# A change to a kernel

A Trainium2 kernel in raw Bass. Each change is traced through the code before it is run; then its result is given, and at the end why.

## The inputs

The reference program's inputs, by name, type and shape:

~~~text
x: float32 [8, 64, 256]
ctx_1024: float32 [8, 1601, 256]
L0_xattn_W_kv: float32 [256, 512]
L0_xattn_W_q: float32 [256, 256]
L0_xattn_W_proj: float32 [256, 256]
L0_xattn_b_proj: float32 [256]
L0_attn_Wq: float32 [256, 256]
L0_attn_bq: float32 [256]
L0_attn_Wk: float32 [256, 256]
L0_attn_bk: float32 [256]
L0_attn_Wv: float32 [256, 256]
L0_attn_bv: float32 [256]
L0_attn_Wo: float32 [256, 256]
L0_attn_bo: float32 [256]
L0_attn_layerscale: float32 [256]
L0_ffn_Wg: float32 [256, 1]
L0_ffn_Wq: float32 [256, 256]
L0_ffn_Wk: float32 [256, 256]
L0_ffn_Wv: float32 [256, 256]
L0_ffn_Wo: float32 [256, 256]
~~~

## The kernel

This version passes the check below. Parts that the changes do not touch are left out, as marked.

~~~python
import math
from contextlib import ExitStack
import concourse.bass as bass
from concourse import mybir
import numpy as np
LAG = 3
AHEAD = 4
K_AT = [0, 1, 2, 3]
AHEAD_AT = [23, 24, 25, 25]
A_AT = [6 + k // 2 for k in range(32)]
V_AT = [(2, 2), (3, 3), (4, 4), (5, 5), (6, 6)] + [(k, k + 1) for k in range(7, 23, 2)]
Q_AT, M_AT, T_AT = 2, 22, 24
CTX_AT = [6, 6, 12, 18]
LATE_FIRST = True
LO_AT = [0, 1, 2, 3, 4, 5, 9, 13, 17, 21, 23, 24, 25]
def schedule(now=True, prepare=True, ahead=True, first=False):
    chunks = [(mh, c) for mh in range(2) for c in range(4)]
    steps, split = [], []
    def project(s):
        split.append(("D",) + s)
        return [s]
    def rests():
        out, split[:] = list(split), []
        return out
    for c in chunks[:AHEAD] if first else []:
        steps += project(("K",) + c + (False,)) + rests()
    for i in range(26):
        late = rests()
        units = [("A", u) for u, at in enumerate(A_AT) if at == i] if prepare else []
        if now:
            steps.append(("S", i))
            if i > 0:
                steps.append(("R", i - 1))
        if prepare:
            steps += [("Q",)] if i == Q_AT else []
            steps += [("M",)] if i == M_AT else []
            for k, at in enumerate(K_AT):
                if at == i:
                    steps += project(("K",) + chunks[AHEAD + k] + (False,))
            if LATE_FIRST:
                steps += late
                late = []
            for kt, at in enumerate(V_AT):
                if i in at:
                    steps += [("W", kt)] if at[0] == i else []
                    if at[1] == i:
                        steps += late + project(("V", kt))
                        late = []
            steps += units[:len(units) // 2]
        steps += late
        for k, at in enumerate(AHEAD_AT):
            if ahead and at == i:
                steps += project(("K",) + chunks[k] + (True,))
        if now and i >= LAG:
            steps.append(("P", i - LAG))
        steps += units[len(units) // 2:]
        if prepare:
            steps += [("T",)] if i == T_AT else []
    if now:
        steps.append(("R", 25))
        for i in range(26 - LAG, 26):
            steps += [("P", i)] + rests()
        steps.append(("E",))
    steps += rests()
    return steps
def perceiver_layer(nc, x, ctxT, w_kv, w_q, w_proj, vecs, w_attn, w_ffn, consts, out):
    f32, f16, bf16 = mybir.dt.float32, mybir.dt.float16, mybir.dt.bfloat16
    ALU, ACT, AX = mybir.AluOpType, mybir.ActivationFunctionType, mybir.AxisListType
    B, NQ, D = 8, 64, 256
    NK = ctxT.shape[3]
    H, DH = 16, 16
    HP = H // 2
    KT = -(-NK // 128)
    HALVES = 2 * KT
    EDGE = [0, 401, 801, 1201, 1601]
    UW = 401
    UNITS = 4 * HP
    PJ_USES = 8 + KT
    NT = 4
    WS = 64.0
    MS_PAIR = float(np.full(2, 4096.0, np.float16).view(np.float32)[0])
    MS = 4096.0
    EXP_SCALE = DH ** -0.5 / (WS * WS)
    EXP_SHIFT = 8.0
    DVE_LO = LO_AT
    POOL_LO = HALVES - len(DVE_LO)
    KD = 12
    EPS = 1e-5
    def knum(kt):
        return min(128, NK - 128 * kt)
    ctx = ExitStack()
    with ctx:
        def sb(name, shape, dt=f32):
            return ctx.enter_context(nc.sbuf_tensor(name, shape, dt))
        def sem(name):
            return ctx.enter_context(nc.semaphore(name))
        KsF = [sb(f"k_stack{i}", [128, HP * NK], f16) for i in range(2)]
        Ks = [k[:, :].rearrange("p (g k) -> p g k", g=HP) for k in KsF]
        ctx32 = [sb(f"ctx{i}", [128, 2, NK]) for i in range(2)]
        ctx_loF = [sb(f"ctx_lo{i}", [128, 2 * NK], f16) for i in range(2)]
        ctx_lo = [c[:, :].rearrange("p (c k) -> p c k", c=2) for c in ctx_loF]
# ... lines 102 to 107 left out
        Qall = sb("q_stack_all", [128, HP, 2, B * NQ], f16)
# ... lines 109 to 112 left out
        CN = sb("consts_sb", [128, consts.shape[1]])
# ... lines 114 to 119 left out
        qmask = CN[:, 394:396]
# ... lines 121 to 131 left out
        rstd = sb("rstd", [128, 2 * NT])
        half = sb("minus_half", [128, 2 * NT])
        vec = sb("vectors", [128, 7, D])
        b_proj, b_q, b_k, b_v, b_o, lscale, w_gate = (vec[:, i, :] for i in range(7))
        w_projs = sb("w_proj_sb", [128, 2, D])
        wa = sb("w_attn_sb", [128, 2, 4 * D])
        wf = sb("w_ffn_sb", [128, 2, 4 * D])
# ... lines 139 to 155 left out
        wq3 = words(KsF[1], 1024, [2, HP, 3 * 32])
        wq32 = words(KsF[1], 2560, [2, D])
        xn = words(KsF[1], 3072, [NT, D])
        xnT = words(KsF[1], 4096, [2, NT * 128])
        OT = words(KsF[0], 0, [2, B, NQ])
# ... lines 161 to 222 left out
        def done_by(stem, k):
            return reader(f"{stem}{k}")
        def use_bank(name):
            return ring[uses.index(name) % 8]
        bank = [ctx.enter_context(nc.psum_tensor(f"bank{i}", [128, 512], f32)) for i in range(2)]
        acc2 = ctx.enter_context(nc.psum_tensor("acc_banks", [128, 2, 512], f32))
        ab2 = ctx.enter_context(nc.psum_tensor("max_banks", [128, 2, 512], f32))
        pjb = [ctx.enter_context(nc.psum_tensor(f"pj{i}", [128, 512], f32)) for i in range(2)]
        ring = [bank[0][:, :], bank[1][:, :], acc2[:, 0, :], acc2[:, 1, :], ab2[:, 0, :], ab2[:, 1, :],
                pjb[0][:, :], pjb[1][:, :]]
        ld_const, ld_x, ld_wkv, ld_wq = sem("ld_const"), sem("ld_x"), sem("ld_wkv"), sem("ld_wq")
        ctx_ld = [sem(f"ctx_loaded{i}") for i in range(2)]
        clo_ready, wh_ready, wl_ready = sem("clo_ready"), sem("wh_ready"), sem("wl_ready")
        fills, wq3_ready, xb_ready = sem("fills"), sem("wq3_ready"), sem("xb_ready")
        ln_step, ln_rstd, xn_ready = sem("ln_step"), sem("ln_rstd"), sem("xn_ready")
        id16_ready, xnT_ps, xnT_ready = sem("id16_ready"), sem("xnT_ps"), sem("xnT_ready")
        q_ps, qh_ready, ql_ready = sem("q_ps"), sem("qh_ready"), sem("ql_ready")
        pj_ready, hi_done, pj_free = sem("pj_ready"), sem("hi_done"), sem("pj_free")
# ... lines 241 to 247 left out
        bank_free = [sem(f"bank_free{i}") for i in range(8)]
        ld_vec, ld_tw, x1_free = sem("ld_vec"), sem("ld_tail_weights"), sem("x1_free")
        ot_ready, x1_ready, x1b_ready = sem("ot_ready"), sem("x1_ready"), sem("x1b_ready")
        ve_ready, rstd_ready, xln_ready = sem("var_eps_ready"), sem("rstd_ready"), sem("xln_ready")
        xT_act, xT_dve, qkn_ready, v2_ready = sem("xT_act"), sem("xT_dve"), sem("qkn_ready"), sem("v2_ready")
        qkT_act, qkT_dve, sg_ready, aT_ready = sem("qkT_act"), sem("qkT_dve"), sem("sg_ready"), sem("aT_ready")
        aT_zero, oT_act, oT_dve, x2_ready = sem("aT_zero"), sem("oT_act"), sem("oT_dve"), sem("x2_ready")
        logit_ready, ge_ready, diag_ready = sem("logit_ready"), sem("ge_ready"), sem("diag_ready")
        q3_ready, kblk_act, kblk_dve = sem("q3_ready"), sem("kblk_act"), sem("kblk_dve")
        v3hi_ready, v3_ready, v3_ones = sem("v3hi_ready"), sem("v3_ready"), sem("v3_ones")
        s3_max, s3_sub, p3_ready = sem("s3_max"), sem("s3_sub"), sem("p3_ready")
        pT_ready, pTlo_ready, vlo3_ready, o3_ready = sem("pT_ready"), sem("pTlo_ready"), sem("vlo3_ready"), sem("o3_ready")
        zT_act, zT_dve, res_ready, stored = sem("zT_act"), sem("zT_dve"), sem("res_ready"), sem("stored")
        dve_step = sem("dve_step")
        steady, first = schedule(), schedule(now=False, first=True)
        before_last, last_phase = schedule(ahead=False), schedule(prepare=False, ahead=False)
        def walk(engine, step):
            def run(steps, b, n, j):
                for s in steps:
                    ahead = s[-1] is True
                    step(s[:4] if s[0] == "D" else s[:3], b, n + 1 if ahead else n, j, j if ahead else 1 - j)
            run(first, -1, 0, 1)
            with engine.Fori(0, 3) as t:
                for j in range(2):
                    run(steady, 2 * t + j, 2 * t + j + 1, j)
            run(before_last, 6, 7, 0)
            run(last_phase, 7, None, 1)
        pj_order = [q[:3] for q in first if q[0] in "KV" and q[-1] is not True]
        def pj_of(s, n, nb):
            idx = pj_order.index(s)
            return PJ_USES * n + idx, pjb[(PJ_USES * nb + idx) % 2]
        def probs_rest(eng, b, i, j, done):
            kn, g = knum(i // 2), (HALVES * j + i) % 4
            eng.wait_ge(exp_done, HALVES * b + i + 3)
            eng.tensor_tensor(out=Plo[0:kn, g, :], in0=P32[0:kn, g, :],
                              in1=P32[0:kn, g, :].bitcast(bf16)[:, 1::2], op=ALU.subtract).then_inc(done, 1)
        block = ctx.enter_context(nc.Block())
        @block.sync
        def _(sp):
            sp.dma_start(x_sb[:, :, :], x.rearrange("(t p) d -> p t d", p=128)).then_inc(ld_x, 16)
            sp.dma_start(CN[:, :], consts).then_inc(ld_const, 16)
            sp.dma_start(wkv32[:, :, :], w_kv.rearrange("(c p) n -> p c n", p=128)).then_inc(ld_wkv, 16)
            sp.dma_start(ctx32[0][:, :, :], ctxT[0].rearrange("c p k -> p c k")).then_inc(ctx_ld[0], 16)
            sp.dma_start(ctx32[1][:, :, :], ctxT[1].rearrange("c p k -> p c k")).then_inc(ctx_ld[1], 16)
            def key_operand(b, n, nb, mh):
                sp.wait_ge(pj_free, PJ_USES * n + pj_order.index(("K", mh, 3)) + 3)
                for g in range(4):
                    part = slice(32 * g, 32 * g + 32)
                    for row, src in ((0, Kh), (32, Kl), (64, Kh)):
                        sp.dma_start(Ks[nb][row:row + 32, 4 * mh + g, :],
                                     src[part, mh, :]).then_inc(ks_ready[mh], 16)
            def phase(b, n, nb, load):
                if load:
                    source = sp.snap(b + 2)
                    sp.wait_ge(pj_ready, PJ_USES * (b + 1))
                    sp.dma_start(ctx32[1 - nb][:, :, :],
                                 ctxT[bass.ds(source, 1)].rearrange("o c p k -> p (o c) k")).then_inc(ctx_ld[1 - nb], 16)
                for mh in range(2):
                    key_operand(b, n, nb, mh)
            phase(-1, 0, 0, False)
            with sp.Fori(0, 3) as t:
                for j in range(2):
                    phase(2 * t + j, 2 * t + j + 1, 1 - j, True)
            phase(6, 7, 1, False)
            out_rows = out.rearrange("(t p) d -> t p d", p=128)
            for t in range(NT):
                sp.wait_ge(res_ready, t + 1)
                sp.dma_start(out_rows[t], res[:, t, :]).then_inc(stored, 16)
            sp.wait_ge(stored, 16 * NT)
        @block.gpsimd
        def _(pool):
            for i in range(2):
                pool.memset(Vs[i][:, :, :, 32:33], WS).then_inc(fills, 1)
            pool.memset(epsc[:, :], EPS).then_inc(fills, 1)
            pool.memset(half[:, :], -0.5).then_inc(fills, 1)
            pool.wait_ge(fills, 4)
            pool.memset(KsF[0][96:98, :].bitcast(f32), MS_PAIR).then_inc(fills, 1)
            pool.wait_ge(fills, 5)
            pool.wait_ge(ln_step, 3)
            pool.tensor_tensor(out=rstd[:, 0:NT], in0=rstd[:, 0:NT], in1=half[:, 0:NT], op=ALU.pow).then_inc(ln_rstd, 1)
            for n in range(2):
                pool.wait_ge(ctx_ld[n], 16)
                for c in range(2):
                    pool.tensor_tensor(out=ctx_lo[n][:, c, :], in0=ctx32[n][:, c, :],
                                       in1=ctx32[n][:, c, :].bitcast(bf16)[:, 1::2], op=ALU.subtract)\
                        .then_inc(clo_ready, 2)
                if n == 0:
                    pool.wait_ge(ql_ready, 2 * HP)
                    pool.wait_ge(clo_ready, 4)
                    pool.memset(KsF[1][96:98, :].bitcast(f32), MS_PAIR).then_inc(fills, 1)
                    pool.wait_ge(fills, 6)
            def phase(b, j, load):
                pieces = [(c, a) for c in range(2) for a in (0, 1)] if load else []
                for i in range(HALVES):
                    for _ in range(CTX_AT.count(i) if pieces else 0):
                        if len(pieces) == 4:
                            pool.wait_ge(ctx_ld[j], 8 * b + 32 if j == 0 else 8 * b + 24)
                        c, a = pieces.pop(0)
                        cols = slice(EDGE[2 * a], EDGE[2 * a + 2])
                        pool.tensor_tensor(out=ctx_lo[j][:, c, cols], in0=ctx32[j][:, c, cols],
                                           in1=ctx32[j][:, c, :].bitcast(bf16)[:, 2 * cols.start + 1:2 * cols.stop:2],
                                           op=ALU.subtract).then_inc(clo_ready, 1)
                    if i not in DVE_LO:
                        probs_rest(pool, b, i, j, lo_pool)
# ... lines 352 to 355 left out
            phase(7, 1, False)
            pool.wait_ge(ld_vec, 16)
            pool.wait_ge(xn_ready, NT)
            for t in range(NT):
# ... lines 360 to 362 left out
            for b in range(B):
                pool.tensor_copy(v3[b][:, :, 32:34], hm2.unsqueeze(1).to_broadcast([128, 8, 2])).then_inc(v3_ones, 1)
            pool.tensor_tensor(out=vec[:, 4, :], in0=b_o, in1=lscale, op=ALU.mult).then_inc(x1_free, 1)
            for k, w in enumerate((NT, 2 * NT, NT)):
                pool.wait_ge(ve_ready, k + 1)
                pool.tensor_tensor(out=rstd[:, 0:w], in0=rstd[:, 0:w], in1=half[:, 0:w], op=ALU.pow)\
                    .then_inc(rstd_ready, 1)
                if k == 0:
                    pool.wait_ge(x1_free, 1)
                    pool.wait_ge(x1_ready, NT)
                    for t in range(NT):
                        pool.tensor_tensor(out=x1b[:, t, :], in0=x1[:, t, :], in1=vec[:, 4, :], op=ALU.add)\
                            .then_inc(x1b_ready, 1)
            for t in range(NT):
                pool.wait_ge(s3_max, t + 1)
                pool.tensor_tensor(out=s3[t], in0=s3[t], in1=max3x[t][:, :].unsqueeze(2).to_broadcast([128, H, NQ]),
                                   op=ALU.subtract).then_inc(s3_sub, 1)
        @block.scalar
        def _(act):
            act.dma_start(wq32[:, :, :], w_q.rearrange("(c p) n -> p c n", p=128)).then_inc(ld_wq, 16)
            act.dma_start(vec[:, :, :], vecs).then_inc(ld_vec, 16)
            act.dma_start(w_projs[:, :, :], w_proj.rearrange("h p n -> p h n")).then_inc(ld_tw, 16)
            act.dma_start(wa[:, :, :], w_attn.rearrange("(c p) n -> p c n", p=128)).then_inc(ld_tw, 16)
            act.dma_start(wf[:, :, :], w_ffn.rearrange("(c p) n -> p c n", p=128)).then_inc(ld_tw, 16)
            act.sem_inc(exp_done, 2)
            act.wait_ge(ld_const, 16)
            act.activation(ident16[:, :], ident, ACT.Copy).then_inc(id16_ready, 1)
            act.wait_ge(ld_wq, 16)
            for r in range(3):
                act.activation(wq3[:, :, :, 32 * r:32 * r + 32],
                               wq32[:, :, :].rearrange("p c (g n) -> p c g n", g=HP), ACT.Copy).then_inc(wq3_ready, 1)
            act.wait_ge(ld_wkv, 16)
            act.activation(Wkv[:, :, :], wkv32[:, :, :], ACT.Copy, scale=WS).then_inc(wh_ready, 1)
            for c in range(2):
                act.wait_ge(xnT_ps, c + 1)
                act.activation(xnT[:, c, :], ring[2 + c], ACT.Copy).then_inc(xnT_ready, 1)
            for g in range(HP):
                act.wait_ge(q_ps, g + 1)
                for h2 in range(2):
                    act.activation(Qall[0:96, g, h2, :], ring[g][0:96, :], ACT.Copy, scale=qmask[0:96, h2:h2 + 1])\
                        .then_inc(qh_ready, 1)
            def step(s, b, n, j, nb):
                if s[0] == "S":
                    i = s[1]
                    kn, g = knum(i // 2), (HALVES * j + i) % 4
                    act.wait_ge(st_ready, HALVES * b + i + 1)
                    act.wait_ge(pv_done, HALVES * b + i + 1)
                    act.activation(P32[0:kn, g, :], bank[i % 2][0:kn, :], ACT.Exp, bias=EXP_SHIFT,
                                   scale=EXP_SCALE).then_inc(exp_done, 1)
                elif s[0] == "K":
                    mh, c = s[1:]
                    p, pj = pj_of(s, n, nb)
                    if (mh, c) == (0, 0) and not (isinstance(n, int) and n == 0):
                        for half_of_heads in range(2):
                            act.wait_ge(ks_ready[half_of_heads], 16 * KD * n)
                    act.wait_ge(pj_ready, p + 1)
                    act.activation(Kh[:, mh, EDGE[c]:EDGE[c + 1]], pj[:, 0:EDGE[c + 1] - EDGE[c]], ACT.Copy)\
                        .then_inc(hi_done, 1)
                elif s[0] == "V":
                    kt = s[1]
                    p, pj = pj_of(s, n, nb)
                    kn = knum(kt)
                    if kt == 0 and not (isinstance(n, int) and n == 0):
                        act.wait_ge(pv_done, HALVES * b + 4)
                    act.wait_ge(pj_ready, p + 1)
                    act.activation(Vs[nb][0:kn, kt, :, 0:32],
                                   pj[0:kn, 0:D].rearrange("p (g n) -> p g n", g=HP), ACT.Copy)\
                        .then_inc(hi_done, 1)
                elif s[0] == "Q":
                    if not (isinstance(n, int) and n == 0):
                        act.wait_ge(st_ready, HALVES * b + 1)
                    else:
                        act.wait_ge(ql_ready, 2 * HP)
                    act.activation(Qcur[nb][0:96, :, :, :], Qall[0:96, :, :, bass.ds(n * NQ, NQ)], ACT.Copy)\
                        .then_inc(qcur_ready, 1)
                elif s[0] == "T":
                    act.wait_ge(mt_ready, n + 1)
                    act.activation(Qcur[nb][96:98, :, :, :].rearrange("p g h q -> p (g h q)"),
                                   ab2[96:98, :, :].rearrange("p a n -> p (a n)"), ACT.Copy)\
                        .then_inc(m_rows, 1)
                elif s[0] == "E":
                    act.wait_ge(pv_done, HALVES * (b + 1) + 4)
                    act.activation(vlo_part[:, :, :].rearrange("p (a g) n -> p a g n", a=2),
                                   acc2[:, :, 0:260].rearrange("p a (g n) -> p a g n", g=4)[:, :, :, 33:65],
                                   ACT.Copy).then_inc(vlo_copied, 1)
            walk(act, step)
            def taken(name):
                act.wait_ge(tail_ps, uses.index(name) + 1)
            def gone(ins, name):
                return ins.then_inc(bank_free[uses.index(name) % 8], 1)
            for k in range(2):
                taken(f"ot{k}")
# ... lines 455 to 462 left out
            for b2 in range(2):
                rows = slice(64 * b2, 64 * b2 + 64)
                last = act.activation(sg[rows, :, :],
                                      use_bank("s2")[rows, :].rearrange("p (t s) -> p t s", t=NT)[:, :, rows],
                                      ACT.Exp, scale=-1.0 / 16.0, bias=math.log(NQ)).then_inc(sg_ready, 1)
            taken("oT0")
            gone(act.activation(oT[:, 0, :], use_bank("oT0"), ACT.Copy), "oT0")
            taken("yT0")
            gone(act.activation(xT[:, 0, :], use_bank("yT0"), ACT.Copy), "yT0")
            act.wait_ge(logit_ready, 1)
            act.activation(gsm[:, 1, :], gsm[:, 0, :], ACT.Exp, scale=-1.0).then_inc(ge_ready, 1)
            for c in range(2):
                taken(f"q3_{c}")
# ... lines 476 to 487 left out
            for what, t in ffn_order:
                if what == "s":
                    act.wait_ge(s3_sub, t + 1)
                    act.activation(s3[t], s3[t], ACT.Exp, scale=DH ** -0.5).then_inc(p3_ready, 1)
                else:
                    for c in range(2):
# ... lines 494 to 504 left out
            taken("zT0")
            gone(act.activation(o3T[:, 0, :], use_bank("zT0"), ACT.Copy), "zT0")
        @block.vector
        def _(dve):
# ... lines 509 to 511 left out
            dve.wait_ge(ld_x, 16)
            for t in range(NT):
                last = dve.bn_stats(stats[:, t, :], x_sb[:, t, :])
            last.then_inc(ln_step, 1)
            dve.wait_ge(ln_step, 1)
            for t in range(NT):
                last = dve.bn_aggr(mv[:, t, :], stats[:, t, :])
            last.then_inc(ln_step, 1)
            dve.wait_ge(ln_step, 2)
            dve.wait_ge(fills, 5)
            dve.tensor_tensor(out=rstd[:, 0:NT], in0=mv[:, 0:NT, 1], in1=epsc[:, 0:NT], op=ALU.add)\
                .then_inc(ln_step, 1)
            dve.wait_ge(ln_rstd, 1)
            for t in range(NT):
                dve.tensor_scalar(xn[:, t, :], x_sb[:, t, :], mv[:, t, 0:1], rstd[:, t:t + 1],
                                  ALU.subtract, ALU.mult).then_inc(xn_ready, 1)
            dve.wait_ge(wh_ready, 1)
            dve.scalar_tensor_tensor(out=Wkv_lo[:, :, :], in0=wkv32[:, :, :], scalar=WS, in1=Wkv[:, :, :],
                                     op0=ALU.mult, op1=ALU.subtract).then_inc(wl_ready, 1)
            for g in range(HP):
                dve.wait_ge(qh_ready, 2 * g + 2)
                for h2 in range(2):
                    dve.scalar_tensor_tensor(out=Qall[64:96, g, h2, :], in0=ring[g][64:96, :],
                                             scalar=qmask[64:96, h2:h2 + 1], in1=Qall[64:96, g, h2, :],
                                             op0=ALU.mult, op1=ALU.subtract).then_inc(ql_ready, 1)
            def step(s, b, n, j, nb):
                if s[0] == "R":
                    if s[1] in DVE_LO:
                        probs_rest(dve, b, s[1], j, lo_dve)
                elif s[0] == "D":
                    s = s[1:]
                    p, pj = pj_of(s, n, nb)
                    dve.wait_ge(hi_done, p + 1)
                    if s[0] == "K":
                        mh, c = s[1:]
                        cols = slice(EDGE[c], EDGE[c + 1])
                        dve.tensor_tensor(out=Kl[:, mh, cols], in0=pj[:, 0:EDGE[c + 1] - EDGE[c]],
                                          in1=Kh[:, mh, cols], op=ALU.subtract).then_inc(pj_free, 1)
                    else:
                        kt, kn = s[1], knum(s[1])
                        V = Vs[nb]
                        dve.tensor_tensor(out=V[0:kn, kt, :, 33:65],
                                          in0=pj[0:kn, 0:D].rearrange("p (g n) -> p g n", g=HP),
                                          in1=V[0:kn, kt, :, 0:32], op=ALU.subtract).then_inc(pj_free, 1)
                elif s[0] == "A":
                    u = s[1]
                    dve.wait_ge(a_ready, UNITS * n + u + 1)
                    dve.tensor_reduce(m2[:, u // 4, u % 4:u % 4 + 1], ab2[:, u % 2, 0:UW], AX.X, ALU.max)\
                        .then_inc(a_free, 1)
                elif s[0] == "M":
                    dve.wait_ge(a_free, UNITS * (n + 1) + 2)
                    dve.tensor_reduce(mneg[:, :], m2[:, :, :], AX.X, ALU.max, negate=True).then_inc(mm_step, 1)
                    dve.wait_ge(mm_step, 2 * n + 1)
                    dve.tensor_scalar(mm[:, :, 0], mneg[:, :], 1.0 / MS, None, ALU.mult).then_inc(mm_step, 1)
                    dve.wait_ge(mm_step, 2 * n + 2)
                    dve.scalar_tensor_tensor(out=mm[:, :, 1], in0=mneg[:, :], scalar=1.0 / MS, in1=mm[:, :, 0],
                                             op0=ALU.mult, op1=ALU.subtract).then_inc(mm_ready, 1)
                elif s[0] == "E":
                    dve.wait_ge(vlo_copied, b + 1)
                    av = acc2[:, :, 0:260].rearrange("p a (g n) -> p a g n", g=4)
                    for h2 in range(2):
                        rows, cols = slice(64 * h2, 64 * h2 + 64), slice(16 * h2, 16 * h2 + 16)
                        dve.tensor_tensor(out=osum[rows, :, :].rearrange("p (a g) n -> p a g n", a=2),
                                          in0=av[rows, :, :, cols],
                                          in1=vlo_part[rows, :, cols].rearrange("p (a g) n -> p a g n", a=2),
                                          op=ALU.add).then_inc(epi_step, 1)
                    dve.reciprocal(rsum[:, :].rearrange("p (a g) -> p a g", a=2), av[:, :, :, 32])\
                        .then_inc(acc_free, 1)
                    dve.wait_ge(acc_free, b + 2)
                    dve.wait_ge(epi_step, 2 * b + 2)
                    dve.tensor_tensor(out=attn_out[:, bass.ds(b, 1), :].rearrange("p o (g n) -> p (o g) n", g=HP),
                                      in0=osum[:, :, :],
                                      in1=rsum[:, :].unsqueeze(2).to_broadcast([128, HP, DH]),
                                      op=ALU.mult).then_inc(attn_ready, 1)
            walk(dve, step)
            chain = [0]
            def link(ins):
                chain[0] += 1
                ins.then_inc(dve_step, 1)
                dve.wait_ge(dve_step, chain[0])
            def taken(name):
                dve.wait_ge(tail_ps, uses.index(name) + 1)
            def gone(ins, name):
                return ins.then_inc(bank_free[uses.index(name) % 8], 1)
            norms = [0]
            def norm(src, w, dst, done):
# ... lines 598 to 659 left out
            def rows_of(v):
                return v.unsqueeze(2).to_broadcast([128, NT, NQ])
            def cols_of(m):
                return m.unsqueeze(1).to_broadcast([128, NT, NQ])
# ... lines 664 to 666 left out
            for h in range(8):
                dve.tensor_scalar(kblk[1][:, h, :], use_bank("k3_1"),
                                  hmask[:, h:h + 1], None, ALU.mult).then_inc(kblk_dve, 1)
            taken("gate")
            G = use_bank("gate")[:, 0:NT * NQ].rearrange("p (t n) -> p t n", t=NT)
# ... lines 672 to 682 left out
            for b in range(B):
                src = use_bank(f"v3_{b}")[:, 0:D].rearrange("p (g n) -> p g n", g=8)
                dve.wait_ge(v3hi_ready, 2 * b + 2)
                for h2 in range(2):
                    cols = slice(16 * h2, 16 * h2 + 16)
                    dve.scalar_tensor_tensor(out=v3[b][:, :, 34 + 16 * h2:50 + 16 * h2], in0=src[:, :, cols],
                                             scalar=hm2[:, h2:h2 + 1], in1=v3[b][:, :, cols],
                                             op0=ALU.mult, op1=ALU.subtract).then_inc(v3_ready, 1)
            taken("sel")
            link(dve.tensor_scalar(negm, use_bank("sel")[:, 0:NT * NQ].rearrange("p (t n) -> p t n", t=NT),
                                   1e30, -1e30, ALU.mult, ALU.add))
            for what, t in ffn_order:
# ... lines 695 to 701 left out
                else:
                    for c in range(2):
                        dve.wait_ge(pT_ready, 2 * t + c + 1)
                        part = pT[t][:, 4 * c:4 * c + 4, :]
                        dve.tensor_tensor(out=pT_lo[t][:, 4 * c:4 * c + 4, :], in0=part,
                                          in1=part.bitcast(bf16)[:, :, 1::2], op=ALU.subtract).then_inc(pTlo_ready, 1)
                    for c in range(2):
                        dve.wait_ge(vlo3_ready, 2 * t + c + 1)
# ... lines 710 to 712 left out
                        dve.tensor_tensor(out=o3[:, t, 128 * c:128 * c + 128].rearrange("p (g n) -> p g n", g=8),
                                          in0=o3s[:, :, :].rearrange("p g (h n) -> p (g h) n", h=2),
                                          in1=o3r[:, :, :].rearrange("p g h -> p (g h)").unsqueeze(2)
                                          .to_broadcast([128, 8, DH]),
                                          op=ALU.mult).then_inc(o3_ready, 1)
            taken("zT1")
            dve.tensor_copy(o3T[:, 1, :], use_bank("zT1")).then_inc(zT_dve, 1)
            for t in range(NT):
                taken(f"out_{t}")
                dve.scalar_tensor_tensor(out=res[:, t, :], in0=use_bank(f"out_{t}")[:, 0:D], scalar=gsm[:, 6, t:t + 1],
                                         in1=x2[:, t, :], op0=ALU.mult, op1=ALU.add).then_inc(res_ready, 1)
        @block.tensor
        def _(pe):
            pe.sem_inc(pv_done, 4)
            pe.wait_ge(ld_const, 16)
            for c in range(2):
                for t in range(NT):
                    pe.wait_ge(xn_ready, t + 1)
                    last = pe.transpose(ring[2 + c][:, 128 * t:128 * t + 128], xn[:, t, 128 * c:128 * c + 128],
                                        ident)
                last.then_inc(xnT_ps, 1)
            pe.wait_ge(xnT_ready, 2)
            pe.wait_ge(wq3_ready, 3)
            for g in range(HP):
                for c in range(2):
                    last = pe.matmul(ring[g][0:96, :], wq3[:, c, g, :],
                                     xnT[:, c, :], start=(c == 0), stop=(c == 1))
                last.then_inc(q_ps, 1)
            pe.wait_ge(ql_ready, 2 * HP)
            pe.wait_ge(wl_ready, 1)
            pe.wait_ge(fills, 5)
            pe.wait_ge(id16_ready, 1)
            def hi(nb, c, a, w):
                return ctx32[nb][:, c, :].bitcast(bf16)[:, 2 * a + 1:2 * (a + w):2]
            def step(s, b, n, j, nb):
                if s[0] == "S":
                    i = s[1]
                    kt, kn = i // 2, knum(i // 2)
                    if i == 0:
                        pe.wait_ge(m_rows, b + 1)
                    pe.wait_ge(exp_done, HALVES * b + i + 1)
                    for q in range(4):
                        g = 4 * (i % 2) + q
                        last = pe.matmul(bank[i % 2][0:kn, 128 * q:128 * q + 128],
                                         Ks[j][0:98, g, 128 * kt:128 * kt + kn],
                                         Qcur[j][0:98, g, :, :].rearrange("p h q -> p (h q)"),
                                         start=True, stop=True)
                    last.then_inc(st_ready, 1)
                elif s[0] == "P":
                    i = s[1]
                    kt, kn, r = i // 2, knum(i // 2), (HALVES * j + i) % 4
# ... lines 764 to 766 left out
                    if i in DVE_LO:
                        pe.wait_ge(lo_dve, len(DVE_LO) * b + DVE_LO.index(i) + 1)
                    else:
                        pool_lo = [q for q in range(HALVES) if q not in DVE_LO]
                        pe.wait_ge(lo_pool, len(pool_lo) * b + pool_lo.index(i) + 1)
                    for q in range(4):
                        g = 4 * (i % 2) + q
                        o = acc2[:, i % 2, 65 * q:65 * q + 65]
                        pe.matmul(o, P32[0:kn, r, 128 * q:128 * q + 128].bitcast(bf16)[:, 1::2],
                                  Vs[j][0:kn, kt, g, :], start=(kt == 0 and q == 0), stop=False,
                                  skip_group_check=True)
                        last = pe.matmul(o[:, 0:33], Plo[0:kn, r, 128 * q:128 * q + 128],
                                         Vs[j][0:kn, kt, g, 0:33], start=False, stop=(kt == KT - 1),
                                         skip_group_check=True)
                    last.then_inc(pv_done, 1)
                elif s[0] in "KVW":
                    p, pj = pj_of(("V", s[1]) if s[0] == "W" else s, n, nb)
                    if s == ("K", 0, 0):
                        pe.wait_ge(clo_ready, 4 * n + 4)
                    if s[0] != "V":
                        pe.wait_ge(pj_free, p + 1)
                    if s[0] == "K":
                        mh, c = s[1:]
                        a, w = EDGE[c], EDGE[c + 1] - EDGE[c]
                        mcol = slice(128 * mh, 128 * mh + 128)
                        todo = [(pj[:, 0:w], W[:, ch, mcol], m(nb, ch, a, w))
                                for ch in range(2)
                                for W, m in ((Wkv, hi), (Wkv_lo, hi),
                                             (Wkv, lambda nb, ch, a, w: ctx_lo[nb][:, ch, a:a + w]))]
                    else:
                        kt, kn = s[1], knum(s[1])
                        a = 128 * kt
                        todo = [(pj[0:kn, 0:D], m, W[:, ch, D:2 * D])
                                for ch in (range(1) if s[0] == "W" else range(1, 2))
                                for m, W in ((hi(nb, ch, a, kn), Wkv), (hi(nb, ch, a, kn), Wkv_lo),
                                             (ctx_lo[nb][:, ch, a:a + kn], Wkv))]
                    for k, (o, l, r) in enumerate(todo):
                        last = pe.matmul(o, l, r, start=(k == 0 and s[0] != "V"),
                                         stop=(k == len(todo) - 1 and s[0] != "W"))
                    if s[0] != "W":
                        last.then_inc(pj_ready, 1)
                elif s[0] == "A":
                    u = s[1]
                    g, a = u // 4, 400 * (u % 4)
                    if u == 0:
                        pe.wait_ge(qcur_ready, n + 1)
                    if u % (UNITS // 2) == 0:
                        pe.wait_ge(ks_ready[2 * u // UNITS], 16 * KD * (n + 1))
                    pe.wait_ge(a_free, UNITS * n + u + 1)
                    pe.matmul(ab2[:, u % 2, 0:UW], Qcur[nb][0:96, g, :, :].rearrange("p h q -> p (h q)"),
                              Ks[nb][0:96, g, a:a + UW], start=True, stop=True).then_inc(a_ready, 1)
                elif s[0] == "T":
                    pe.wait_ge(mm_ready, n + 1)
                    for g in range(HP):
                        last = pe.matmul(ab2[96:98, g // 4, 128 * (g % 4):128 * (g % 4) + 128], mm[:, g, :],
                                         ident16[:, :], start=(g % 4 == 0), stop=(g % 4 == 3),
                                         skip_group_check=True)
                    last.then_inc(mt_ready, 1)
            walk(pe, step)
            def begin(name):
                k = uses.index(name)
                if k >= 8:
                    wait_for, count = reader(uses[k - 8])
                    pe.wait_ge(wait_for, count)
                return use_bank(name)
            def finish(ins):
                ins.then_inc(tail_ps, 1)
            def transposed(name, src, w=NT):
                o = begin(name)
                for t in range(w):
                    last = pe.transpose(o[:, 128 * t:128 * t + 128], src(t), ident)
                finish(last)
            def product(o, pairs):
                for k, (l, r) in enumerate(pairs):
                    last = pe.matmul(o, l, r, start=(k == 0), stop=(k == len(pairs) - 1))
                return last
# ... lines 843 to 846 left out
            for k in range(2):
                pe.wait_ge(*done_by("ot", k))
            pe.wait_ge(ld_tw, 48)
            for t in range(NT):
                finish(product(begin(f"x1_{t}")[:, 0:D],
# ... lines 852 to 943 left out
def host_constants():
    import numpy as np
    p = np.arange(128)[:, None]
    c = np.arange(128)[None, :]
    parts = [p == c, p // 64 == c // 64, p % 64 == c[:, :64], c[:, :64] < p % 64, p // 16 == c[:, :8],
             64.0 * (p // 64 == c[:, :2]), 64.0 * ((p % 32) // 16 == c[:, :2])]
    return np.concatenate([np.asarray(m, np.float32) for m in parts], axis=1)
def kernel(**inputs):
# ... lines 952 to 955 left out
    B, NQ, D = a["x"].shape
    NK = a["ctx_1024"].shape[1]
    w_proj = a["L0_xattn_W_proj"].reshape(8, 2, 16, D).transpose(1, 0, 2, 3).reshape(2, 128, D)
# ... lines 959 to 973 left out
    args = [nc.dram_tensor(k, v.shape, mybir.dt.from_np(v.dtype), kind="ExternalInput").ap() for k, v in arrays.items()]
    out = nc.dram_tensor("out", (B * NQ, D), mybir.dt.float32, kind="ExternalOutput").ap()
# ... lines 976 to 979 left out
~~~

## The check

Each version is built for the chip and then run in the instruction-level simulator with its race detector on. The run must end, and the outputs must be finite and agree with the reference within bounds. A version can fail by a data race, a semaphore race, a deadlock, NaN or inf, wrong values, a read of memory that it has not written, or a refusal by the build. The simulator fills memory that was never written with NaN and refuses most reads of bytes that still belong to an earlier tile.

## Change 1, to the kernel above

~~~diff
--- before.py
+++ after.py
@@ -5,15 +5,16 @@
 import numpy as np
 LAG = 3
 AHEAD = 4
-K_AT = [0, 1, 2, 3]
+K_AT = [0, 1, 2, 2]
 AHEAD_AT = [23, 24, 25, 25]
 A_AT = [6 + k // 2 for k in range(32)]
 V_AT = [(2, 2), (3, 3), (4, 4), (5, 5), (6, 6)] + [(k, k + 1) for k in range(7, 23, 2)]
+V_FIRST = 6
 Q_AT, M_AT, T_AT = 2, 22, 24
 CTX_AT = [6, 6, 12, 18]
 LATE_FIRST = True
 LO_AT = [0, 1, 2, 3, 4, 5, 9, 13, 17, 21, 23, 24, 25]
-def schedule(now=True, prepare=True, ahead=True, first=False):
+def schedule(prepare=True, ahead=True):
     chunks = [(mh, c) for mh in range(2) for c in range(4)]
     steps, split = [], []
     def project(s):
@@ -22,15 +23,10 @@
     def rests():
         out, split[:] = list(split), []
         return out
-    for c in chunks[:AHEAD] if first else []:
-        steps += project(("K",) + c + (False,)) + rests()
     for i in range(26):
         late = rests()
         units = [("A", u) for u, at in enumerate(A_AT) if at == i] if prepare else []
-        if now:
-            steps.append(("S", i))
-            if i > 0:
-                steps.append(("R", i - 1))
+        steps += [("S", i)] + ([("R", i - 1)] if i > 0 else [])
         if prepare:
             steps += [("Q",)] if i == Q_AT else []
             steps += [("M",)] if i == M_AT else []
@@ -51,17 +47,36 @@
         for k, at in enumerate(AHEAD_AT):
             if ahead and at == i:
                 steps += project(("K",) + chunks[k] + (True,))
-        if now and i >= LAG:
+        if i >= LAG:
             steps.append(("P", i - LAG))
         steps += units[len(units) // 2:]
         if prepare:
             steps += [("T",)] if i == T_AT else []
-    if now:
-        steps.append(("R", 25))
-        for i in range(26 - LAG, 26):
-            steps += [("P", i)] + rests()
-        steps.append(("E",))
-    steps += rests()
+    steps.append(("R", 25))
+    for i in range(26 - LAG, 26):
+        steps += [("P", i)] + rests()
+    steps.append(("E",))
+    return steps
+def preparation():
+    chunks = [(mh, c) for mh in range(2) for c in range(4)]
+    steps = [("G", 0), ("G", 1), ("G", 2)]
+    for k, c in enumerate(chunks):
+        steps += [("K",) + c + (False,)]
+        if k >= 3 and k < 8:
+            steps.append(("G", k))
+        steps += [("D", "K") + c + (False,)]
+    steps.append(("Q",))
+    v = 0
+    for u in range(32):
+        while v < V_FIRST or (v < 13 and u == 4 * (v - V_FIRST) + 2):
+            steps += [("W", v), ("V", v)] + ([("D", "V", v)] if u == 0 else [])
+            v += 1
+        steps.append(("A", u))
+        if u and steps[-2] == ("V", v - 1):
+            steps.append(("D", "V", v - 1))
+    steps.append(("M",))
+    for c in chunks[:AHEAD]:
+        steps += [("K",) + c + (True,), ("D", "K") + c + (True,)] + ([("T",)] if c[1] == 0 else [])
     return steps
 def perceiver_layer(nc, x, ctxT, w_kv, w_q, w_proj, vecs, w_attn, w_ffn, consts, out):
     f32, f16, bf16 = mybir.dt.float32, mybir.dt.float16, mybir.dt.bfloat16
@@ -259,7 +274,7 @@
         pT_ready, pTlo_ready, vlo3_ready, o3_ready = sem("pT_ready"), sem("pTlo_ready"), sem("vlo3_ready"), sem("o3_ready")
         zT_act, zT_dve, res_ready, stored = sem("zT_act"), sem("zT_dve"), sem("res_ready"), sem("stored")
         dve_step = sem("dve_step")
-        steady, first = schedule(), schedule(now=False, first=True)
+        steady, first = schedule(), preparation()
         before_last, last_phase = schedule(ahead=False), schedule(prepare=False, ahead=False)
         def walk(engine, step):
             def run(steps, b, n, j):
@@ -272,7 +287,7 @@
                     run(steady, 2 * t + j, 2 * t + j + 1, j)
             run(before_last, 6, 7, 0)
             run(last_phase, 7, None, 1)
-        pj_order = [q[:3] for q in first if q[0] in "KV" and q[-1] is not True]
+        pj_order = [q[:3] for q in first if q[0] in ("K", "V") and q[-1] is not True]
         def pj_of(s, n, nb):
             idx = pj_order.index(s)
             return PJ_USES * n + idx, pjb[(PJ_USES * nb + idx) % 2]
@@ -305,6 +320,10 @@
                 for mh in range(2):
                     key_operand(b, n, nb, mh)
             phase(-1, 0, 0, False)
+            sp.dma_start(vec[:, :, :], vecs).then_inc(ld_vec, 16)
+            sp.dma_start(w_projs[:, :, :], w_proj.rearrange("h p n -> p h n")).then_inc(ld_tw, 16)
+            sp.dma_start(wa[:, :, :], w_attn.rearrange("(c p) n -> p c n", p=128)).then_inc(ld_tw, 16)
+            sp.dma_start(wf[:, :, :], w_ffn.rearrange("(c p) n -> p c n", p=128)).then_inc(ld_tw, 16)
             with sp.Fori(0, 3) as t:
                 for j in range(2):
                     phase(2 * t + j, 2 * t + j + 1, 1 - j, True)
@@ -321,13 +340,15 @@
             pool.memset(epsc[:, :], EPS).then_inc(fills, 1)
             pool.memset(half[:, :], -0.5).then_inc(fills, 1)
             pool.wait_ge(fills, 4)
+            pool.wait_ge(ln_step, 3)
+            pool.tensor_tensor(out=rstd[:, 0:NT], in0=rstd[:, 0:NT], in1=half[:, 0:NT], op=ALU.pow).then_inc(ln_rstd, 1)
+            pool.wait_ge(fills, 4)
+            pool.wait_ge(ln_rstd, 1)
             pool.memset(KsF[0][96:98, :].bitcast(f32), MS_PAIR).then_inc(fills, 1)
             pool.wait_ge(fills, 5)
-            pool.wait_ge(ln_step, 3)
-            pool.tensor_tensor(out=rstd[:, 0:NT], in0=rstd[:, 0:NT], in1=half[:, 0:NT], op=ALU.pow).then_inc(ln_rstd, 1)
             for n in range(2):
                 pool.wait_ge(ctx_ld[n], 16)
-                for c in range(2):
+                for c in range(1 if n == 0 else 0, 2):
                     pool.tensor_tensor(out=ctx_lo[n][:, c, :], in0=ctx32[n][:, c, :],
                                        in1=ctx32[n][:, c, :].bitcast(bf16)[:, 1::2], op=ALU.subtract)\
                         .then_inc(clo_ready, 2)
@@ -380,10 +401,6 @@
         @block.scalar
         def _(act):
             act.dma_start(wq32[:, :, :], w_q.rearrange("(c p) n -> p c n", p=128)).then_inc(ld_wq, 16)
-            act.dma_start(vec[:, :, :], vecs).then_inc(ld_vec, 16)
-            act.dma_start(w_projs[:, :, :], w_proj.rearrange("h p n -> p h n")).then_inc(ld_tw, 16)
-            act.dma_start(wa[:, :, :], w_attn.rearrange("(c p) n -> p c n", p=128)).then_inc(ld_tw, 16)
-            act.dma_start(wf[:, :, :], w_ffn.rearrange("(c p) n -> p c n", p=128)).then_inc(ld_tw, 16)
             act.sem_inc(exp_done, 2)
             act.wait_ge(ld_const, 16)
             act.activation(ident16[:, :], ident, ACT.Copy).then_inc(id16_ready, 1)
@@ -396,11 +413,6 @@
             for c in range(2):
                 act.wait_ge(xnT_ps, c + 1)
                 act.activation(xnT[:, c, :], ring[2 + c], ACT.Copy).then_inc(xnT_ready, 1)
-            for g in range(HP):
-                act.wait_ge(q_ps, g + 1)
-                for h2 in range(2):
-                    act.activation(Qall[0:96, g, h2, :], ring[g][0:96, :], ACT.Copy, scale=qmask[0:96, h2:h2 + 1])\
-                        .then_inc(qh_ready, 1)
             def step(s, b, n, j, nb):
                 if s[0] == "S":
                     i = s[1]
@@ -409,6 +421,12 @@
                     act.wait_ge(pv_done, HALVES * b + i + 1)
                     act.activation(P32[0:kn, g, :], bank[i % 2][0:kn, :], ACT.Exp, bias=EXP_SHIFT,
                                    scale=EXP_SCALE).then_inc(exp_done, 1)
+                elif s[0] == "G":
+                    g = s[1]
+                    act.wait_ge(q_ps, g + 1)
+                    for h2 in range(2):
+                        act.activation(Qall[0:96, g, h2, :], ring[g % 6][0:96, :], ACT.Copy,
+                                       scale=qmask[0:96, h2:h2 + 1]).then_inc(qh_ready, 1)
                 elif s[0] == "K":
                     mh, c = s[1:]
                     p, pj = pj_of(s, n, nb)
@@ -518,7 +536,7 @@
                 last = dve.bn_aggr(mv[:, t, :], stats[:, t, :])
             last.then_inc(ln_step, 1)
             dve.wait_ge(ln_step, 2)
-            dve.wait_ge(fills, 5)
+            dve.wait_ge(fills, 4)
             dve.tensor_tensor(out=rstd[:, 0:NT], in0=mv[:, 0:NT, 1], in1=epsc[:, 0:NT], op=ALU.add)\
                 .then_inc(ln_step, 1)
             dve.wait_ge(ln_rstd, 1)
@@ -528,16 +546,20 @@
             dve.wait_ge(wh_ready, 1)
             dve.scalar_tensor_tensor(out=Wkv_lo[:, :, :], in0=wkv32[:, :, :], scalar=WS, in1=Wkv[:, :, :],
                                      op0=ALU.mult, op1=ALU.subtract).then_inc(wl_ready, 1)
-            for g in range(HP):
-                dve.wait_ge(qh_ready, 2 * g + 2)
-                for h2 in range(2):
-                    dve.scalar_tensor_tensor(out=Qall[64:96, g, h2, :], in0=ring[g][64:96, :],
-                                             scalar=qmask[64:96, h2:h2 + 1], in1=Qall[64:96, g, h2, :],
-                                             op0=ALU.mult, op1=ALU.subtract).then_inc(ql_ready, 1)
+            dve.wait_ge(ctx_ld[0], 16)
+            dve.tensor_tensor(out=ctx_lo[0][:, 0, :], in0=ctx32[0][:, 0, :],
+                              in1=ctx32[0][:, 0, :].bitcast(bf16)[:, 1::2], op=ALU.subtract).then_inc(clo_ready, 2)
             def step(s, b, n, j, nb):
                 if s[0] == "R":
                     if s[1] in DVE_LO:
                         probs_rest(dve, b, s[1], j, lo_dve)
+                elif s[0] == "G":
+                    g = s[1]
+                    dve.wait_ge(qh_ready, 2 * g + 2)
+                    for h2 in range(2):
+                        dve.scalar_tensor_tensor(out=Qall[64:96, g, h2, :], in0=ring[g % 6][64:96, :],
+                                                 scalar=qmask[64:96, h2:h2 + 1], in1=Qall[64:96, g, h2, :],
+                                                 op0=ALU.mult, op1=ALU.subtract).then_inc(ql_ready, 1)
                 elif s[0] == "D":
                     s = s[1:]
                     p, pj = pj_of(s, n, nb)
@@ -733,15 +755,6 @@
                 last.then_inc(xnT_ps, 1)
             pe.wait_ge(xnT_ready, 2)
             pe.wait_ge(wq3_ready, 3)
-            for g in range(HP):
-                for c in range(2):
-                    last = pe.matmul(ring[g][0:96, :], wq3[:, c, g, :],
-                                     xnT[:, c, :], start=(c == 0), stop=(c == 1))
-                last.then_inc(q_ps, 1)
-            pe.wait_ge(ql_ready, 2 * HP)
-            pe.wait_ge(wl_ready, 1)
-            pe.wait_ge(fills, 5)
-            pe.wait_ge(id16_ready, 1)
             def hi(nb, c, a, w):
                 return ctx32[nb][:, c, :].bitcast(bf16)[:, 2 * a + 1:2 * (a + w):2]
             def step(s, b, n, j, nb):
@@ -750,6 +763,7 @@
                     kt, kn = i // 2, knum(i // 2)
                     if i == 0:
                         pe.wait_ge(m_rows, b + 1)
+                        pe.wait_ge(fills, 6)
                     pe.wait_ge(exp_done, HALVES * b + i + 1)
                     for q in range(4):
                         g = 4 * (i % 2) + q
@@ -779,10 +793,19 @@
                                          Vs[j][0:kn, kt, g, 0:33], start=False, stop=(kt == KT - 1),
                                          skip_group_check=True)
                     last.then_inc(pv_done, 1)
+                elif s[0] == "G":
+                    g = s[1]
+                    if g >= 6:
+                        pe.wait_ge(ql_ready, 2 * (g - 6) + 2)
+                    for c in range(2):
+                        last = pe.matmul(ring[g % 6][0:96, :], wq3[:, c, g, :], xnT[:, c, :], start=(c == 0), stop=(c == 1))
+                    last.then_inc(q_ps, 1)
                 elif s[0] in "KVW":
                     p, pj = pj_of(("V", s[1]) if s[0] == "W" else s, n, nb)
                     if s == ("K", 0, 0):
                         pe.wait_ge(clo_ready, 4 * n + 4)
+                        if isinstance(n, int) and n == 0:
+                            pe.wait_ge(wl_ready, 1)
                     if s[0] != "V":
                         pe.wait_ge(pj_free, p + 1)
                     if s[0] == "K":
@@ -810,6 +833,8 @@
                     g, a = u // 4, 400 * (u % 4)
                     if u == 0:
                         pe.wait_ge(qcur_ready, n + 1)
+                        if isinstance(n, int) and n == 0:
+                            pe.wait_ge(ql_ready, 2 * HP)
                     if u % (UNITS // 2) == 0:
                         pe.wait_ge(ks_ready[2 * u // UNITS], 16 * KD * (n + 1))
                     pe.wait_ge(a_free, UNITS * n + u + 1)
@@ -817,6 +842,8 @@
                               Ks[nb][0:96, g, a:a + UW], start=True, stop=True).then_inc(a_ready, 1)
                 elif s[0] == "T":
                     pe.wait_ge(mm_ready, n + 1)
+                    if isinstance(n, int) and n == 0:
+                        pe.wait_ge(id16_ready, 1)
                     for g in range(HP):
                         last = pe.matmul(ab2[96:98, g // 4, 128 * (g % 4):128 * (g % 4) + 128], mm[:, g, :],
                                          ident16[:, :], start=(g % 4 == 0), stop=(g % 4 == 3),
~~~

### Trace

1. The hunks, in order.
- `K_AT` becomes `[0, 1, 2, 2]`, moving the last K chunk one step earlier; `V_FIRST = 6` is new.
- `schedule` loses `now` and `first`; `preparation()` builds the first list, with steps G, K, D, Q, W, V, A, M, T.
- The `pj_order` filter is a tuple test.
- SP takes the DMAs of `vec`, `w_projs`, `wa`, `wf` from ACT, after `phase(-1)`.
- Pool: `KsF[0]` memset moved behind the pow; `ctx_lo[0]` chunk 0 left to DVE (`clo_ready` +2).
- ACT, DVE, PE: the query loop becomes step G on `ring[g % 6]`.
- DVE waits `fills` 4, not 5.
- PE: four waits removed; `fills` 6 at S, `wl_ready` at K(0,0), `ql_ready` 16 at A0, `id16_ready` at T.

2. Does `pj_order` match every schedule? `preparation` gives K(0,0)..K(1,3) as 0..7, then V0..V12 as 8..20: 21 uses, equal to `PJ_USES = 8 + KT` with NK 1601, KT 13. V: `v < 6` emits V0..V5 at u=0; then `u == 4 * (v - 6) + 2` gives V6 at 2, V7 at 6, V12 at 26. Each later V is followed by A(u), so `steps[-2] == ("V", v-1)` adds its D. In `schedule` the four ahead chunks come first, K4 at i=0, K5 at 1, K6 and K7 at 2, and W0/V0 follow in the same i=2 pass. The old order had V0 before K7; `K_AT` was changed to fit. Same order, so the indices agree.

3. Can i=2 of a steady phase deadlock, now that three projections fall there? `pj_free` must start at 2 for `pe.wait_ge(pj_free, p + 1)` to let the first two K through (the initial increment is left out). W0 then needs D K6. DVE has D K5 in the late list of i=2, and D K6, D K7, D V0 in that of i=3, behind R2. R2 waits `exp_done >= 26b+5`, that is exp 2, which needs PE's S2 and `pv_done >= 26b+3`. S2 precedes K6 and W0 on PE; ACT takes S2 before K6. `pv_done` already holds 4 + 26b. So R2 ends, D K6 follows, W0 runs, and ACT K7 and V0 get their `pj_ready`. D V0 needs ACT's V0, whose `pv_done >= 26b+4` holds. W1 at i=3 needs D K7. No cycle. S3 on PE needs only exp 1.

4. Can the first list deadlock? PE: G0 G1 G2 K0 K1 K2 K3 G3 K4 G4 K5 G5 K6 G6 K7 G7. ACT has the same order. DVE: G0 G1 G2 D0 D1 D2 G3 D3 G4 D4 ... G7 D7. K2 needs D0, K3 needs D1, K4 needs D2, which stands before G3. K5 needs D3, behind G3, issued on PE before K4. K7 needs D5, behind G5, issued before K6. W0 needs D6, behind G6. All point backwards. Before the walk, DVE waits `wh_ready` (ACT, before `xnT`) and `ctx_ld[0]`; pool waits `ln_step` 3, which DVE gives after `fills` 4, counted by pool's first four memsets. No cycle.

5. Do the G banks collide with other uses? G0..G5 take ring 0..5; K uses `pjb`, ring 6 and 7, which G no longer touches. `xnT` used rings 2 and 3; PE has waited `xnT_ready` 2. G6 rewrites ring 0 after `ql_ready >= 2`, both DVE operations of g=0, each behind `qh_ready >= 2`, so ACT's reads have ended as well. G7 waits 4 for ring 1. A writes ring 4 and 5 after `ql_ready >= 16`. S on ring 0, 1 and P on ring 2, 3 come later on PE, behind that wait. The Trainium skill's PSUM page makes any two engines on one bank and quadrant an error, so the semaphores have to order each pair; they do.

6. What did the removed PE waits protect? `fills` 5: rows 96:98 of `KsF[0]`. Those rows are read only by S with `Ks[j][0:98]`, now behind `fills` 6, which also covers `KsF[1]` and the `Vs` column 32 read by P. A reads rows 0:96. `wl_ready`: at K(0,0), n=0. It implies `Wkv` too, since DVE waited `wh_ready`. `id16_ready`: T is the printed reader in the walk and waits. `ql_ready`: A0 and ACT's Q wait for 16.

7. Is `clo_ready` sound with two engines adding? For n=0, DVE adds 2 and pool adds 2; PE waits 4. Could pool's n=1 additions meet that wait early? Pool does `wait_ge(clo_ready, 4)` before n=1, so 4 means DVE and pool. K(0,0) ahead waits 8: both n=1 chunks. Both writers waited `ctx_ld[0]`, so PE's read of `ctx32[0]` is also ordered. The DVE operands are f32 and a strided bf16 view, all SBUF, the form `probs_rest` gives DVE.

8. Is anything still live when overwritten earlier than before? `wq3` and `xnT` live in `KsF[1]`, and G7 now reads them while K runs. The `KsF[1]` memset waits `ql_ready` 16. SP writes `Ks[1]` first for n=1, after frees that follow G7 on DVE. For n=0 SP writes `Ks[0]` rows 0:96, beside the `KsF[0]` memset on rows 96:98. The left-out views (102-112, 139-155) cannot be checked; `x_sb` and `wkv32` are last read in the printed code before `wl_ready` or `ql_ready`, which K or the memset waits on.

9. Ahead K in the first list: n+1 = 1, nb = j = 1. ACT waits `ks_ready[0]` and `[1]` at 192: 12 DMAs of 16 each per half, issued by SP after `pj_free` 6 and 10, that is 4 and 8 frees. All are reached. p = 21 needs `pj_free` 22, 20 frees, through V11. Bank (21+0)%2 = 1, after V12 in 0. T follows K(0,0): `mm_ready` comes from M after all `a_free`, so `ab2` is free.

10. Moved loads: `vec`, `w_projs`, `wa`, `wf` have their own tensors; pool waits `ld_vec` 16 and PE `ld_tw` 48, the full totals. SP reaches them after `phase(-1)`, which the first list satisfies. DVE's `fills` 4 covers `epsc`; pool's pow has `fills` 4 for `half`.

11. `n` is an integer in the first list, so the added `isinstance` waits are emitted once there. `s[0] in "KVW"` does not catch G, taken earlier. The final `rests()` dropped from `schedule` was empty for the lists that `schedule` still builds, since the first P tail step already empties `split`.

12. Forecast: no fault found. The riskiest access is G6 reusing `ring[0]` while K projections run, closed by `pe.wait_ge(ql_ready, 2 * (g - 6) + 2)`; next is the i=2 triple projection, closed by R2's dependence on S2 alone. The residue is the hidden buffer views. The version should pass.

Verdict before the run: it passes the check (chance of passing: 87 in 100).

### Result

The version passed the check.

## Why change 1 passed

A near version failed with a data race:

~~~text
PsumBankConflict: PSUM bank conflict (core 0): PE WRITE(pj0) and the earlier DVE READ(pj0) both use PSUM bank 6, partitions 0-31, and nothing orders them: the earlier instruction is DVE instruction #100 and engine PE is only synchronized with DVE instructions through #98.
Prior Instruction I-1571 : DVE TensorTensor wait:S[hi_done]>=R[DVE_tmp_1568] out=[dt.float16@k_lo_set+2802:[[3202, 128], [1, 400]]] in=[dt.float32@pj0_set:[[512, 128], [1, 400]], dt.float16@k_hi_set+2802:[[3202, 128], [1, 400]]] op=AluOpType.subtract  update:S[pj_free]++1
[cut]
~~~

From that version to this one:

~~~diff
--- before.py
+++ after.py
@@ -6,5 +6,5 @@
 LAG = 3
 AHEAD = 4
-K_AT = [0, 1, 2, 3]
+K_AT = [0, 1, 2, 2]
 AHEAD_AT = [23, 24, 25, 25]
 A_AT = [6 + k // 2 for k in range(32)]
~~~

The place that could most easily break is the numbering of the `pj` slots. `pj_of` takes a projection's slot and counts from `pj_order`, which now comes from `preparation()`: K(1,3) is 7, V0 is 8, V1 is 9. The counts are sound only if `schedule` issues in that order. `K_AT = [0, 1, 2, 2]` ensures it: at i=2 K(1,2), K(1,3), then V0.

The near version has `K_AT = [0, 1, 2, 3]`, so V0 came before K(1,3). V1 shares K(1,3)'s bank, and `pe.wait_ge(pj_free, p + 1)` asks for 21n+10. With two slots free at the start (an initial count not printed), that is eight frees within that n's 21 uses: K(0,0) to K(1,2) and V0, not K(1,3).

The message fits. Offset 2802 is 1601+1201, K(1,3)'s `Kl` write. DVE order D V0, R3, D K(1,3) matches #98 to #100. The PE writer is likely V1's `W` step; the message does not name it. Now the eighth free is K(1,3)'s.

The older kernel, also with `[0, 1, 2, 3]`, was protected because `pj_order` came from `schedule` itself. The deciding rule, that a count names a use only when issue order equals numbering, is from the code; the conflict itself is in the message and the Trainium skill's PSUM page.

On a chip. No chip run of this version is shown, and a pass in the simulator leaves that open.

The trace in hindsight. Step 2 decided it: it compared `pj_order` with the new issue order and noted "The old order had V0 before K7". Step 3 added that "W1 at i=3 needs D K7", which is the order that the near version lost. 

Steps 3, 4 and 9 take two initial `pj_free` counts from a left-out line; the near message, with PE synchronized through #98, fits that value. Step 8 left the hidden views open; the pass settles them for the checker only.

To carry over. When a slot number or semaphore count is looked up in an order list, and the list gets a new generator, compare it item by item with the issue order of every other schedule that uses it.
